# A change to a kernel

A Trainium2 kernel in Tile for eight cores. Each change is traced through the code before it is run; then its result is given, and at the end why.

## The reference

~~~python
import numpy as np
import jax
import jax.numpy as jnp
def _softmax(x, axis=-1):
    return jax.nn.softmax(x, axis=axis)
def _gelu(x):
    return jax.nn.gelu(x, approximate=True)
def _silu(x):
    return jax.nn.silu(x)
def _sigmoid(x):
    return jax.nn.sigmoid(x)
def _layernorm(x, axis=-1, eps=1e-05):
    m = jnp.mean(x, axis=axis, keepdims=True)
    v = jnp.var(x, axis=axis, keepdims=True)
    return (x - m) / jnp.sqrt(v + eps)
def _scatter_add(tgt, idx, src, axis=0):
    return tgt.at[idx].add(src)
def _segment_sum(src, seg, n):
    return jax.ops.segment_sum(src, seg, n)
kernel_name = 'mk_recurrent_d1_jaxref_r8_319757'
def setup_float32(seed: int=0):
    np.random.seed(seed)
    _w = jnp.asarray
    def _L0_attn_setup():
        import jax, jax.numpy as jnp
        import numpy as np
        D_MODEL = 128
        N_SCALES = 2
        R_MIN, R_MAX = (0.9, 0.999)
        TH_MIN, TH_MAX = (0.01, 1.0)
        B, S, D_IN = (4, 512, 128)
        D_PER = D_MODEL // N_SCALES
        def _scan_op(q_i, q_j):
            a_i, b_i = q_i
            a_j, b_j = q_j
            return (a_i * a_j, a_j * b_i + b_j)
        key = jax.random.key(0)
        ks = jax.random.split(key, 16)
        scale = 1.0 / np.sqrt(D_IN)
        inp = {'x': jax.random.normal(ks[0], (B, S, D_IN), jnp.float32)}
        k = 1
        for i in range(N_SCALES):
            inp[f'W_re{i}'] = jax.random.normal(ks[k], (D_IN, D_PER), jnp.float32) * scale
            k += 1
            inp[f'b_re{i}'] = jnp.zeros((D_PER,), jnp.float32)
            inp[f'W_im{i}'] = jax.random.normal(ks[k], (D_IN, D_PER), jnp.float32) * scale
            k += 1
            inp[f'b_im{i}'] = jnp.zeros((D_PER,), jnp.float32)
        inp['W_gate'] = jax.random.normal(ks[k], (D_MODEL, D_MODEL), jnp.float32) * (1.0 / np.sqrt(D_MODEL))
        inp['b_gate'] = jnp.zeros((D_MODEL,), jnp.float32)
        return inp
    _L0_attn_in = _L0_attn_setup()
    def _L0_ffn_setup():
        import jax, jax.numpy as jnp
        import numpy as np
        B, T, D = (1, 128, 128)
        E, S, H = (8, 2, 512)
        key = jax.random.key(0)
        kx, kg, k1, k2, k3 = jax.random.split(key, 5)
        X = jax.random.normal(kx, (B, T, D), jnp.float32)
        Wg = jax.random.normal(kg, (D, E), jnp.float32) * 0.02
        bg = jnp.zeros((E,), jnp.float32)
        W1 = jax.random.normal(k1, (E, D, H), jnp.float32) * 0.02
        W3 = jax.random.normal(k3, (E, D, H), jnp.float32) * 0.02
        W2 = jax.random.normal(k2, (E, H, D), jnp.float32) * 0.02
        return {'X': X, 'Wg': Wg, 'bg': bg, 'W1': W1, 'W2': W2, 'W3': W3}
    _L0_ffn_in = _L0_ffn_setup()
    _d = {'L0_attn_x': _L0_attn_in['x'], 'L0_attn_W_re0': _L0_attn_in['W_re0'], 'L0_attn_b_re0': _L0_attn_in['b_re0'], 'L0_attn_W_im0': _L0_attn_in['W_im0'], 'L0_attn_b_im0': _L0_attn_in['b_im0'], 'L0_attn_W_re1': _L0_attn_in['W_re1'], 'L0_attn_b_re1': _L0_attn_in['b_re1'], 'L0_attn_W_im1': _L0_attn_in['W_im1'], 'L0_attn_b_im1': _L0_attn_in['b_im1'], 'L0_attn_W_gate': _L0_attn_in['W_gate'], 'L0_attn_b_gate': _L0_attn_in['b_gate'], 'L0_ffn_Wg': _L0_ffn_in['Wg'], 'L0_ffn_bg': _L0_ffn_in['bg'], 'L0_ffn_W1': _L0_ffn_in['W1'], 'L0_ffn_W2': _L0_ffn_in['W2'], 'L0_ffn_W3': _L0_ffn_in['W3']}
    _x0 = _d['L0_attn_x']
    _d['L0_attn_x'] = jax.random.normal(jax.random.fold_in(jax.random.key(0), 1), (16, 256, 128), dtype=_x0.dtype)
    del _x0
    return _d
def reference_float32(L0_attn_x, L0_attn_W_re0, L0_attn_b_re0, L0_attn_W_im0, L0_attn_b_im0, L0_attn_W_re1, L0_attn_b_re1, L0_attn_W_im1, L0_attn_b_im1, L0_attn_W_gate, L0_attn_b_gate, L0_ffn_Wg, L0_ffn_bg, L0_ffn_W1, L0_ffn_W2, L0_ffn_W3):
    def _L0_attn_ref(x, W_re0, b_re0, W_im0, b_im0, W_re1, b_re1, W_im1, b_im1, W_gate, b_gate):
        import jax, jax.numpy as jnp
        import numpy as np
        D_MODEL = 128
        N_SCALES = 2
        R_MIN, R_MAX = (0.9, 0.999)
        TH_MIN, TH_MAX = (0.01, 1.0)
        B, S, D_IN = (4, 512, 128)
        D_PER = D_MODEL // N_SCALES
        def _scan_op(q_i, q_j):
            a_i, b_i = q_i
            a_j, b_j = q_j
            return (a_i * a_j, a_j * b_i + b_j)
        r_vals = np.linspace(R_MAX, R_MIN, N_SCALES)
        th_vals = np.linspace(TH_MIN, TH_MAX, N_SCALES)
        Ws = [(W_re0, b_re0, W_im0, b_im0), (W_re1, b_re1, W_im1, b_im1)]
        h_scales = []
        for i in range(N_SCALES):
            r = float(r_vals[i])
            theta = float(th_vals[i])
            a_c = np.complex64(r * np.exp(1j * theta))
            W_re, b_re, W_im, b_im = Ws[i]
            b = (x @ W_re + b_re + 1j * (x @ W_im + b_im)).astype(jnp.complex64) * (1.0 - r)
            a = jnp.full(b.shape, a_c, dtype=jnp.complex64)
            _, h = jax.lax.associative_scan(_scan_op, (a, b), axis=1)
            h_scales.append(h.real)
        h = jnp.concatenate(h_scales, axis=-1)
        gate = jax.nn.sigmoid(h @ W_gate + b_gate)
        return gate * h
    def _L0_ffn_ref(X, Wg, bg, W1, W2, W3):
        import jax, jax.numpy as jnp
        import numpy as np
        B, T, D = (1, 128, 128)
        E, S, H = (8, 2, 512)
        logits = jnp.einsum('btd,de->bte', X, Wg) + bg
        topv, topi = jax.lax.top_k(logits, S)
        w = jax.nn.softmax(topv, axis=-1)
        xs = X[:, :, None, :] * w[..., None]
        out = X
        for e in range(E):
            h = jax.nn.silu(jnp.einsum('btsd,dh->btsh', xs, W1[e])) * jnp.einsum('btsd,dh->btsh', xs, W3[e])
            y = jnp.einsum('btsh,hd->btsd', h, W2[e])
            mask = (topi == e)[..., None]
            out = out + jnp.where(mask, y, 0.0).sum(axis=2)
        return out
    x = L0_attn_x
    xn = _layernorm(x, axis=-1)
    s = _L0_attn_ref(xn, L0_attn_W_re0, L0_attn_b_re0, L0_attn_W_im0, L0_attn_b_im0, L0_attn_W_re1, L0_attn_b_re1, L0_attn_W_im1, L0_attn_b_im1, L0_attn_W_gate, L0_attn_b_gate)
    g = _silu(_L0_ffn_ref(xn, L0_ffn_Wg, L0_ffn_bg, L0_ffn_W1, L0_ffn_W2, L0_ffn_W3))
    x = x + s * g
    return x
_drawn_inputs = setup_float32
def setup_float32(seed=0):
    import zlib
    import numpy as np
    out = dict(_drawn_inputs(seed))
    spreads = {'L0_attn_b_re0': (0.0, 0.8),
     'L0_attn_b_im0': (0.0, 0.8),
     'L0_attn_b_re1': (0.0, 0.8),
     'L0_attn_b_im1': (0.0, 0.8),
     'L0_attn_b_gate': (0.0, 0.8),
     'L0_ffn_bg': (0.0, 0.8)}
    factors = {'L0_attn_W_re0': 8.0,
     'L0_attn_W_im0': 8.0,
     'L0_attn_W_gate': 8.0,
     'L0_ffn_Wg': 8.0,
     'L0_ffn_W1': 8.0,
     'L0_ffn_W2': 8.0,
     'L0_ffn_W3': 8.0}
    for name, (base, spread) in spreads.items():
        noise = np.random.default_rng([zlib.crc32(name.encode()), seed]).standard_normal(out[name].shape)
        drawn = base * np.exp(spread * noise) if base else spread * noise
        out[name] = jnp.asarray(drawn.astype(out[name].dtype))
    for name, factor in factors.items():
        out[name] = (out[name] * factor).astype(out[name].dtype)
    return out
def setup_inputs():
    return {k: jnp.asarray(v).astype(jnp.bfloat16) for k, v in setup_float32(0).items()}
def reference(**inputs):
    out = reference_float32(**{k: v.astype(jnp.float32) for k, v in inputs.items()})
    return jax.tree.map(lambda v: v.astype(jnp.bfloat16), out)
~~~

## The kernel

This version passes the check below.

~~~python
import ml_dtypes
import numpy as np
from concourse import bass, mybir
from concourse.libnrt import (
    PhysicalAddress,
    get_dma_mask_from_physical,
    logical_to_physical_core_id,
)
AF = mybir.ActivationFunctionType
OP = mybir.AluOpType
AX = mybir.AxisListType
BF = mybir.dt.bfloat16
F32 = mybir.dt.float32
I32 = mybir.dt.int32
ET = mybir.EngineType
E, D, H = 8, 128, 512
R_SC = (0.999, 0.9)
TH_SC = (0.01, 1.0)
def input_shard_spec():
    return {"L0_attn_x": (("core_a", "core_b", "hbm"), None, None)}
def _small_consts():
    eye = np.eye(128)
    cen = eye - 1.0 / 128
    return np.concatenate([eye, 0.5 * eye, cen], 1).astype(ml_dtypes.bfloat16)
def _scan_consts():
    p = np.arange(128)
    out = np.zeros((128, 4, 3, 128))
    for s in range(2):
        r, th = R_SC[s], TH_SC[s]
        for i, d in enumerate((-1, 0, 1)):
            k = 2 * (p[None, :] - p[:, None]) + d
            mag = np.where(k >= 0, 0.5 * (1 - r) * r ** np.maximum(k, 0), 0.0)
            out[:, 2 * s, i] = mag * np.cos(th * k)
            out[:, 2 * s + 1, i] = -mag * np.sin(th * k)
    return out.reshape(128, -1).astype(ml_dtypes.bfloat16)
def kernel(tc, ins, outs):
    nc = tc.nc
    out = outs[0]
    P = "L0_attn_"
    x = ins[P + "x"]
    cs_d = nc.inline_tensor(_small_consts(), name="k_small")
    tt_d = nc.inline_tensor(_scan_consts(), name="k_scan")
    pe, act, dve, pool, sp = nc.tensor, nc.scalar, nc.vector, nc.gpsimd, nc.sync
    with (
        tc.sbuf_pool(name="sb", bufs=1) as sb,
        tc.sbuf_pool(name="wk", bufs=3) as wk,
        tc.psum_pool(name="psa", bufs=2) as psA,
        tc.psum_pool(name="psb", bufs=3) as psB,
        tc.psum_pool(name="psm", bufs=1) as psM,
        tc.psum_pool(name="pso", bufs=2) as psO,
    ):
        recv = [sb.tile([128, 8, 256], BF, name=f"recv{h}") for h in range(2)]
        for h in range(2):
            pool.memset(recv[h][:], 0.0)
        with tc.collective(
            replica_groups=[list(range(8))], shared_outs=[r[:] for r in recv], sems=2
        ) as cc:
            x_sb = sb.tile([128, 4, 128], BF, name="x_sb")
            sp.dma_start(
                out=x_sb[:].rearrange("p (b c) d -> p b (c d)", c=2),
                in_=x.rearrange("b (p c) d -> p b (c d)", c=2),
            )
            cs = sb.tile([128, 384], BF, name="cs")
            act.dma_start(out=cs[:], in_=cs_d[:, :])
            eye, heye, cen = cs[:, 0:128], cs[:, 128:256], cs[:, 256:384]
            wg = sb.tile([128, E], BF, name="wg")
            sp.dma_start(out=wg[:], in_=ins["L0_ffn_Wg"][:, :])
            bg = sb.tile([128, E], BF, name="bg")
            pool.dma_start(out=bg[:], in_=ins["L0_ffn_bg"][:].partition_broadcast(128))
            wb = sb.tile([128, 4, 64], BF, name="wb")
            bb = sb.tile([1, 4, 64], BF, name="bb")
            for i, nm in enumerate(("re0", "im0", "re1", "im1")):
                act.dma_start(out=wb[:, i, :], in_=ins[P + "W_" + nm][:, :])
                pool.dma_start(out=bb[:, i, :], in_=ins[P + "b_" + nm][:].unsqueeze(0))
            w1 = sb.tile([128, E, H], BF, name="w1")
            w3 = sb.tile([128, E, H], BF, name="w3")
            w2 = sb.tile([128, E, 4, D], BF, name="w2")
            W1, W3 = (ins["L0_ffn_" + k].rearrange("e d h -> d e h") for k in ("W1", "W3"))
            W2 = ins["L0_ffn_W2"].rearrange("e (p j) d -> p e j d", j=4)
            tt = sb.tile([128, 4, 384], BF, name="tt")
            def load_w(lo, hi):
                sl = slice(lo, hi)
                sp.dma_start(out=w1[:, sl], in_=W1[:, sl])
                sp.dma_start(out=w3[:, sl], in_=W3[:, sl])
                sp.dma_start(out=w2[:, sl], in_=W2[:, sl])
            load_w(0, 1)
            sp.dma_start(out=tt[:].rearrange("p a b -> p (a b)"), in_=tt_d[:, :])
            wgate = sb.tile([128, 128], BF, name="wgate")
            sp.dma_start(out=wgate[:], in_=ins[P + "W_gate"][:, :])
            bgate = sb.tile([128, 1], BF, name="bgate")
            pool.dma_start(out=bgate[:], in_=ins[P + "b_gate"][:].unsqueeze(1))
            load_w(1, 2)
            load_w(2, 4)
            load_w(4, 6)
            load_w(6, 8)
            ones = sb.tile([1, 128], BF, name="ones")
            dve.memset(ones[:], 1.0)
            tie = sb.tile([128, 4, E], I32, name="tie")
            pool.iota(tie[:], [[0, 4], [-1, E]], base=7, channel_multiplier=0)
            ps_xt = psA.tile([128, 512], BF, name="ps_xt", tag="A")
            for c in range(4):
                pe.transpose(ps_xt[:, c * 128:(c + 1) * 128], x_sb[:, c, :], eye)
            xt = sb.tile([128, 512], BF, name="xt")
            act.copy(xt[:], ps_xt[:])
            ps_wg = psB.tile([128, E], F32, name="ps_wg", tag="B")
            pe.matmul(ps_wg[:], cen, wg[:])
            wghl = sb.tile([128, 2, E], BF, name="wghl")
            dve.tensor_copy(wghl[:, 0, :], ps_wg[:])
            dve.tensor_tensor(wghl[:, 1, :], ps_wg[:], wghl[:, 0, :], OP.subtract)
            ps_l = psM.tile([128, 4, E], F32, name="ps_l", tag="M")
            for c in range(4):
                for k in range(2):
                    pe.matmul(ps_l[:, c, :], xt[:, c * 128:(c + 1) * 128], wghl[:, k, :],
                              start=(k == 0), stop=(k == 1))
            st = sb.tile([128, 4, 6], F32, name="st")
            mv = sb.tile([128, 4, 2], F32, name="mv")
            for c in range(4):
                dve.bn_stats(st[:, c, :], x_sb[:, c, :])
            for c in range(4):
                dve.bn_aggr(mv[:, c, :], st[:, c, :])
            rstd = sb.tile([128, 4, 1], F32, name="rstd")
            eps = sb.tile([128, 1], F32, name="eps")
            dve.memset(eps[:], 1e-5)
            sd = sb.tile([128, 4, 1], F32, name="sd")
            act.activation(sd[:], mv[:, :, 1:2], AF.Sqrt, bias=eps[:])
            dve.reciprocal(rstd[:], sd[:])
            xn = sb.tile([128, 4, 128], BF, name="xn")
            for c in range(4):
                dve.tensor_scalar(xn[:, c, :], x_sb[:, c, :], mv[:, c, 0:1], rstd[:, c, :],
                                  OP.subtract, OP.mult)
            l0 = sb.tile([128, 4, E], F32, name="l0")
            dve.tensor_tensor(l0[:], ps_l[:], rstd[:].to_broadcast([128, 4, E]), OP.mult)
            l1 = sb.tile([128, 4, E], F32, name="l1")
            dve.tensor_tensor(l1[:], l0[:], bg[:].unsqueeze(1).to_broadcast([128, 4, E]), OP.add)
            lg = sb.tile([128, 4, E], F32, name="lg")
            dve.scalar_tensor_tensor(lg[:].bitcast(I32), l1[:].bitcast(I32), -8, tie[:],
                                     OP.bitwise_and, OP.bitwise_or)
            m8 = sb.tile([128, 4, 8], F32, name="m8")
            for c in range(4):
                dve.max(m8[:, c, :], lg[:, c, :])
            sm = sb.tile([128, 4, 1], F32, name="sm")
            dve.tensor_tensor(sm[:], m8[:, :, 0:1], m8[:, :, 1:2], OP.add)
            u = sb.tile([128, 4, E], F32, name="u")
            dve.scalar_tensor_tensor(u[:], lg[:], 2.0, sm[:].to_broadcast([128, 4, E]),
                                     OP.mult, OP.subtract)
            th = sb.tile([128, 4, E], F32, name="th")
            act.activation(th[:], u[:], AF.Tanh, scale=0.5)
            mk = sb.tile([128, 4, E], F32, name="mk")
            dve.tensor_tensor(mk[:], lg[:], m8[:, :, 1:2].to_broadcast([128, 4, E]), OP.is_ge)
            wt = sb.tile([128, 4, E], BF, name="wt")
            dve.scalar_tensor_tensor(wt[:], th[:], 1.0, mk[:], OP.add, OP.mult)
            ps_xn = psA.tile([128, 512], BF, name="ps_xn", tag="A")
            for c in range(4):
                pe.transpose(ps_xn[:, c * 128:(c + 1) * 128], xn[:, c, :], eye)
            xnt = sb.tile([128, 512], BF, name="xnt")
            act.copy(xnt[:], ps_xn[:])
            xs = [sb.tile([128, 512], BF, name=f"xs{e}") for e in range(E)]
            def make_xs(e):
                ps_w = psM.tile([128, 512], F32, name="ps_w", tag="M")
                for c in range(4):
                    pe.matmul(ps_w[:, c * 128:(c + 1) * 128],
                              wt[:, c, e:e + 1].to_broadcast([128, 128]), heye)
                if e < 2:
                    dve.tensor_tensor(xs[e][:], ps_w[:], xnt[:], OP.mult)
                else:
                    wbc = wk.tile([128, 512], BF, name="wbc")
                    act.copy(wbc[:], ps_w[:])
                    pool.tensor_tensor(xs[e][:], wbc[:], xnt[:], OP.mult)
            make_xs(0)
            ps_b = [psB.tile([128, 2, 256], F32, name="ps_b", tag="B") for _ in range(2)]
            bt = sb.tile([128, 4, 256], BF, name="bt")
            for c in range(4):
                pb = ps_b[c // 2][:, c % 2, :]
                pe.matmul(pb, xnt[:, c * 128:(c + 1) * 128], wb[:].rearrange("p a b -> p (a b)"),
                          start=True, stop=False)
                pe.matmul(pb, ones[:], bb[:].rearrange("p a b -> p (a b)"), start=False, stop=True)
            for i in range(2):
                act.copy(bt[:, 2 * i:2 * i + 2, :], ps_b[i][:])
            ps_h = psB.tile([128, 512], F32, name="ps_h", tag="B")
            for b in range(2):
                for s in range(2):
                    o = ps_h[s * 64:(s + 1) * 64, b * 256:(b + 1) * 256]
                    n = 0
                    for ri in range(2):
                        k = 2 * s + ri
                        for c in range(2):
                            pe.matmul(o, bt[:, 2 * b + c, k * 64:(k + 1) * 64],
                                      tt[:, k, (1 - c) * 128:(1 - c) * 128 + 256],
                                      start=(n == 0), stop=(n == 3))
                            n += 1
            h2 = sb.tile([128, 512], BF, name="h2")
            act.copy(h2[:], ps_h[:])
            ps_g = psA.tile([128, 512], F32, name="ps_g", tag="A")
            pe.matmul(ps_g[:], wgate[:], h2[:])
            hbg = sb.tile([128, 1], F32, name="hbg")
            dve.tensor_scalar(hbg[:], bgate[:], 0.5, None, OP.mult)
            tg = sb.tile([128, 512], BF, name="tg")
            act.activation(tg[:], ps_g[:], AF.Tanh, bias=hbg[:])
            s_g = sb.tile([128, 512], BF, name="s_g")
            dve.scalar_tensor_tensor(s_g[:], tg[:], 1.0, h2[:], OP.add, OP.mult)
            make_xs(1)
            acc = [psO.tile([128, 256], F32, name="acc", tag="O") for _ in range(2)]
            units = [(h, e, jp) for h in range(2) for e in range(E) for jp in range(2)]
            hid = {}
            def up(i):
                h, e, jp = units[i]
                cols = slice(h * 256, (h + 1) * 256)
                pa = psA.tile([128, 2, 256], F32, name="pa", tag="A")
                pb = psB.tile([128, 2, 256], F32, name="pb", tag="B")
                for w, pt in ((w1, pa), (w3, pb)):
                    for jj in range(2):
                        j = 2 * jp + jj
                        pe.matmul(pt[:, jj, :], w[:, e, :].rearrange("d (p j) -> d j p", j=4)[:, j, :],
                                  xs[e][:, cols])
                sa = wk.tile([128, 2, 256], BF, name="sa")
                act.activation(sa[:], pa[:], AF.Silu)
                hd = wk.tile([128, 2, 256], BF, name="hd")
                dve.tensor_tensor(hd[:], pb[:], sa[:], OP.mult)
                hid[i] = hd
            def down(i):
                h, e, jp = units[i]
                if e == 0 and jp == 0:
                    pe.matmul(acc[h][:], eye, xnt[:, h * 256:(h + 1) * 256], start=True, stop=False)
                hd = hid.pop(i)
                for jj in range(2):
                    j = 2 * jp + jj
                    pe.matmul(acc[h][:], w2[:, e, j, :], hd[:, jj, :], start=False,
                              stop=(e == E - 1 and j == 3))
            def finish(h):
                cols = slice(h * 256, (h + 1) * 256)
                g = wk.tile([128, 256], BF, name="g")
                act.activation(g[:], acc[h][:], AF.Silu)
                sg = wk.tile([128, 256], BF, name="sg")
                dve.tensor_tensor(sg[:], g[:], s_g[:, cols], OP.mult)
                ps_t = psM.tile([128, 256], BF, name="ps_t", tag="M")
                for c in range(2):
                    pe.transpose(ps_t[:, c * 128:(c + 1) * 128], sg[:, c * 128:(c + 1) * 128], eye)
                mine = sb.tile([128, 256], BF, name=f"mine{h}")
                dve.tensor_tensor(mine[:], ps_t[:],
                                  x_sb[:, 2 * h:2 * h + 2, :].rearrange("p c d -> p (c d)"), OP.add)
                rows = out[:, :, :].rearrange("(r h) (p c) d -> h p r (c d)", h=2, c=2)[h]
                for arm in tc.SwitchCoreId([ET.Pool], n=256):
                    me = arm.logical % 8
                    base = arm.logical - me
                    ph = int(arm) % 128
                    if me == 0:
                        tot = 0
                        for r in range(1, 8):
                            src = logical_to_physical_core_id(base + r, arm.node_id_4, trn_type="TRN2")
                            tot += bin(get_dma_mask_from_physical(src, ph)).count("1")
                        cc.wait_entry_barrier(synchronizes=[recv[h][:]])
                        cc.wait_inc(cc.sems[h], tot, acquire=[recv[h][:]])
                    else:
                        dst = logical_to_physical_core_id(base, arm.node_id_4, trn_type="TRN2")
                        pa = PhysicalAddress.from_phys(dst, node_id=arm.node_id_4)
                        cc.remote_dma(recv[h][:, me, :], mine[:], remote_sem=cc.sems[h],
                                      pid=pa.pnc, routing_id=pa.rid,
                                      dma_engine_mask=get_dma_mask_from_physical(ph, dst))
                sp.dma_start(out=rows[:, 0, :], in_=mine[:])
                sp.dma_start(out=rows[:, 1:, :], in_=recv[h][:, 1:, :])
            n = len(units)
            for i in range(n + 2):
                if i < n:
                    up(i)
                    h, e, jp = units[i]
                    if h == 0 and jp == 0 and e + 2 < E:
                        make_xs(e + 2)
                if i >= 2:
                    down(i - 2)
                    if i - 2 == n // 2 - 1:
                        finish(0)
            finish(1)
~~~

## The check

Each version is built for the chip and then run in the instruction-level simulator with its race detector on. The run must end, and the outputs must be finite and agree with the reference within bounds. A version can fail by a data race, a semaphore race, a deadlock, NaN or inf, wrong values, a read of memory that it has not written, or a refusal by the build. The simulator fills memory that was never written with NaN and refuses most reads of bytes that still belong to an earlier tile. Tile gives a tile its slot at its first write; tiles of one tag take their slots in the order in which the code first writes them, while other ready work may be reordered; a deadlock over slots is found when the kernel is built. The race detector takes semaphore waits and drains, with what follows from them, as order. Queue order serves between TensorE's matmuls and transposes, except in the row-tile case below; on another engine it does not order a compute instruction's write after an earlier compute instruction's read, whatever the distance. It also counts as data races, when nothing orders them, two engines on one PSUM bank and 32-partition quadrant, reads included; two matmuls from different row tiles of one tiling mode into one bank and quadrant; and two Pool instructions in which different Q7 cores both read or both write the same 16 partitions, the cores being counted from each operand's start partition. A wait on an engine's compute instruction covers its earlier compute instructions. Most reads of SBUF or PSUM bytes last written under another tensor's name are refused, padding included.

## Change 1, to the kernel above

~~~diff
--- before.py
+++ after.py
@@ -1,6 +1,6 @@
 import ml_dtypes
 import numpy as np
-from concourse import bass, mybir
+from concourse import bass, dve_ops, mybir
 from concourse.libnrt import (
     PhysicalAddress,
     get_dma_mask_from_physical,
@@ -10,18 +10,42 @@
 OP = mybir.AluOpType
 AX = mybir.AxisListType
 BF = mybir.dt.bfloat16
+F16 = mybir.dt.float16
 F32 = mybir.dt.float32
 I32 = mybir.dt.int32
+U16 = mybir.dt.uint16
 ET = mybir.EngineType
 E, D, H = 8, 128, 512
+CAP = 256
+PADC = 264
+BIG = 3.38e38
+RND16 = float(2 ** 27)
 R_SC = (0.999, 0.9)
 TH_SC = (0.01, 1.0)
+GRP = ((0, 3), (3, 6), (6, 8))
 def input_shard_spec():
     return {"L0_attn_x": (("core_a", "core_b", "hbm"), None, None)}
-def _small_consts():
+def _consts_a():
     eye = np.eye(128)
-    cen = eye - 1.0 / 128
-    return np.concatenate([eye, 0.5 * eye, cen], 1).astype(ml_dtypes.bfloat16)
+    return np.concatenate([eye, eye - 1.0 / 128], 1).astype(ml_dtypes.bfloat16)
+def _consts_b():
+    p = np.arange(128)
+    low = (p[:, None] < p[None, :]).astype(np.float64)
+    one = np.ones((128, 128))
+    eb = np.zeros((128, 4 * E))
+    eb[0] = np.tile(256.0 * np.arange(E), 4)
+    eb[1] = -7.5
+    return np.concatenate([low, one, eb], 1).astype(ml_dtypes.bfloat16)
+def _consts_c():
+    p = np.arange(128)
+    it16 = np.tile(p % 16 - 7.5, (128, 1))
+    col = np.tile(16 * np.arange(128), (128, 1))
+    val = np.stack([k * 256 + c * 128 + p for k in range(2) for b in range(2) for c in range(2)], 1)
+    blk = (p[:, None] // 16 == np.arange(8)[None, :]).astype(np.float64)
+    sel = (p[:, None] % 16 == p[None, :] % 16).astype(np.float64)
+    rst = np.tile((np.arange(16) % 8 != 0).astype(np.float64), (128, 1))
+    eb = np.tile(256.0 * (np.arange(16) % 8), (128, 1))
+    return np.concatenate([it16, col, val, blk, sel, rst, eb], 1).astype(np.float16)
 def _scan_consts():
     p = np.arange(128)
     out = np.zeros((128, 4, 3, 128))
@@ -38,7 +62,9 @@
     out = outs[0]
     P = "L0_attn_"
     x = ins[P + "x"]
-    cs_d = nc.inline_tensor(_small_consts(), name="k_small")
+    ca_d = nc.inline_tensor(_consts_a(), name="k_a")
+    cb_d = nc.inline_tensor(_consts_b(), name="k_b")
+    cc_d = nc.inline_tensor(_consts_c(), name="k_c")
     tt_d = nc.inline_tensor(_scan_consts(), name="k_scan")
     pe, act, dve, pool, sp = nc.tensor, nc.scalar, nc.vector, nc.gpsimd, nc.sync
     with (
@@ -46,31 +72,37 @@
         tc.sbuf_pool(name="wk", bufs=3) as wk,
         tc.psum_pool(name="psa", bufs=2) as psA,
         tc.psum_pool(name="psb", bufs=3) as psB,
-        tc.psum_pool(name="psm", bufs=1) as psM,
-        tc.psum_pool(name="pso", bufs=2) as psO,
+        tc.psum_pool(name="psy", bufs=1) as psY,
     ):
+        x_sb = sb.tile([128, 4, 128], BF, name="x_sb")
         recv = [sb.tile([128, 8, 256], BF, name=f"recv{h}") for h in range(2)]
         for h in range(2):
-            pool.memset(recv[h][:], 0.0)
+            dve.memset(recv[h][:], 0.0)
         with tc.collective(
             replica_groups=[list(range(8))], shared_outs=[r[:] for r in recv], sems=2
         ) as cc:
-            x_sb = sb.tile([128, 4, 128], BF, name="x_sb")
             sp.dma_start(
                 out=x_sb[:].rearrange("p (b c) d -> p b (c d)", c=2),
                 in_=x.rearrange("b (p c) d -> p b (c d)", c=2),
             )
-            cs = sb.tile([128, 384], BF, name="cs")
-            act.dma_start(out=cs[:], in_=cs_d[:, :])
-            eye, heye, cen = cs[:, 0:128], cs[:, 128:256], cs[:, 256:384]
+            ca = sb.tile([128, 256], BF, name="ca")
+            act.dma_start(out=ca[:], in_=ca_d[:, :])
+            eye, cen = ca[:, 0:128], ca[:, 128:256]
             wg = sb.tile([128, E], BF, name="wg")
             sp.dma_start(out=wg[:], in_=ins["L0_ffn_Wg"][:, :])
             bg = sb.tile([128, E], BF, name="bg")
             pool.dma_start(out=bg[:], in_=ins["L0_ffn_bg"][:].partition_broadcast(128))
+            cb = sb.tile([128, 288], BF, name="cb")
+            pool.dma_start(out=cb[:], in_=cb_d[:, :])
+            low, one, eb = cb[:, 0:128], cb[:, 128:256], cb[:, 256:288]
+            ck = sb.tile([128, 432], F16, name="ck")
+            act.dma_start(out=ck[:], in_=cc_d[:, :])
+            it16, col16, valc = ck[:, 0:128], ck[:, 128:256], ck[:, 256:264]
+            blk, sel, rst, eb2 = ck[:, 264:272], ck[:, 272:400], ck[:, 400:416], ck[:, 416:432]
             wb = sb.tile([128, 4, 64], BF, name="wb")
             bb = sb.tile([1, 4, 64], BF, name="bb")
             for i, nm in enumerate(("re0", "im0", "re1", "im1")):
-                act.dma_start(out=wb[:, i, :], in_=ins[P + "W_" + nm][:, :])
+                pool.dma_start(out=wb[:, i, :], in_=ins[P + "W_" + nm][:, :])
                 pool.dma_start(out=bb[:, i, :], in_=ins[P + "b_" + nm][:].unsqueeze(0))
             w1 = sb.tile([128, E, H], BF, name="w1")
             w3 = sb.tile([128, E, H], BF, name="w3")
@@ -78,6 +110,8 @@
             W1, W3 = (ins["L0_ffn_" + k].rearrange("e d h -> d e h") for k in ("W1", "W3"))
             W2 = ins["L0_ffn_W2"].rearrange("e (p j) d -> p e j d", j=4)
             tt = sb.tile([128, 4, 384], BF, name="tt")
+            wgate = sb.tile([128, 128], BF, name="wgate")
+            bgate = sb.tile([1, 128], BF, name="bgate")
             def load_w(lo, hi):
                 sl = slice(lo, hi)
                 sp.dma_start(out=w1[:, sl], in_=W1[:, sl])
@@ -85,49 +119,64 @@
                 sp.dma_start(out=w2[:, sl], in_=W2[:, sl])
             load_w(0, 1)
             sp.dma_start(out=tt[:].rearrange("p a b -> p (a b)"), in_=tt_d[:, :])
-            wgate = sb.tile([128, 128], BF, name="wgate")
-            sp.dma_start(out=wgate[:], in_=ins[P + "W_gate"][:, :])
-            bgate = sb.tile([128, 1], BF, name="bgate")
-            pool.dma_start(out=bgate[:], in_=ins[P + "b_gate"][:].unsqueeze(1))
             load_w(1, 2)
             load_w(2, 4)
             load_w(4, 6)
             load_w(6, 8)
+            pool.dma_start(out=wgate[:], in_=ins[P + "W_gate"][:, :])
+            pool.dma_start(out=bgate[:], in_=ins[P + "b_gate"][:].unsqueeze(0))
+            ctx = tc.manual_schedule(engines={ET.PE, ET.Activation, ET.DVE})
+            ctx.__enter__()
+            act.preload_act_table_set("sqrt_and_others") if 0 else None
+            eps = sb.tile([128, 1], F32, name="eps")
+            dve.memset(eps[:], 1e-5)
+            zero = sb.tile([128, 512], BF, name="zero")
+            dve.memset(zero[:], 0.0)
             ones = sb.tile([1, 128], BF, name="ones")
             dve.memset(ones[:], 1.0)
+            val = sb.tile([128, 8], F32, name="val")
+            dve.tensor_copy(val[:], valc)
             tie = sb.tile([128, 4, E], I32, name="tie")
             pool.iota(tie[:], [[0, 4], [-1, E]], base=7, channel_multiplier=0)
-            ps_xt = psA.tile([128, 512], BF, name="ps_xt", tag="A")
+            idx = [sb.tile([128, 130], U16, name=f"idx{b}") for b in range(2)]
+            idy = [sb.tile([128, 34], U16, name=f"idy{b}") for b in range(2)]
+            yall = [sb.tile([128, 768], BF, name=f"yall{b}") for b in range(2)]
+            for b in range(2):
+                pool.memset(idx[b][:, 128:130], 0)
+                pool.memset(idy[b][:, 32:34], 0)
+                pool.memset(yall[b][:], 0.0)
+            y_ps = psY.tile([128, 2, CAP], F32, name="y_ps")
+            pe.matmul(y_ps[:].rearrange("p a b -> p (a b)"), zero[:, 0:128], zero[:])
+            ps_xt = psB.tile([128, 512], BF, name="ps_xt", tag="B")
             for c in range(4):
                 pe.transpose(ps_xt[:, c * 128:(c + 1) * 128], x_sb[:, c, :], eye)
-            xt = sb.tile([128, 512], BF, name="xt")
-            act.copy(xt[:], ps_xt[:])
             ps_wg = psB.tile([128, E], F32, name="ps_wg", tag="B")
             pe.matmul(ps_wg[:], cen, wg[:])
+            xt = sb.tile([128, 512], BF, name="xt")
+            for i in range(2):
+                act.copy(xt[:, i * 256:(i + 1) * 256], ps_xt[:, i * 256:(i + 1) * 256])
+            st = sb.tile([128, 4, 6], F32, name="st")
+            mv = sb.tile([128, 4, 2], F32, name="mv")
+            for c in range(4):
+                dve.bn_stats(st[:, c, :], x_sb[:, c, :])
+            for c in range(4):
+                dve.bn_aggr(mv[:, c, :], st[:, c, :])
             wghl = sb.tile([128, 2, E], BF, name="wghl")
             dve.tensor_copy(wghl[:, 0, :], ps_wg[:])
             dve.tensor_tensor(wghl[:, 1, :], ps_wg[:], wghl[:, 0, :], OP.subtract)
-            ps_l = psM.tile([128, 4, E], F32, name="ps_l", tag="M")
+            ps_l = psB.tile([128, 4, E], F32, name="ps_l", tag="B")
             for c in range(4):
                 for k in range(2):
                     pe.matmul(ps_l[:, c, :], xt[:, c * 128:(c + 1) * 128], wghl[:, k, :],
                               start=(k == 0), stop=(k == 1))
-            st = sb.tile([128, 4, 6], F32, name="st")
-            mv = sb.tile([128, 4, 2], F32, name="mv")
-            for c in range(4):
-                dve.bn_stats(st[:, c, :], x_sb[:, c, :])
-            for c in range(4):
-                dve.bn_aggr(mv[:, c, :], st[:, c, :])
-            rstd = sb.tile([128, 4, 1], F32, name="rstd")
-            eps = sb.tile([128, 1], F32, name="eps")
-            dve.memset(eps[:], 1e-5)
             sd = sb.tile([128, 4, 1], F32, name="sd")
             act.activation(sd[:], mv[:, :, 1:2], AF.Sqrt, bias=eps[:])
+            rstd = sb.tile([128, 4, 1], F32, name="rstd")
             dve.reciprocal(rstd[:], sd[:])
             xn = sb.tile([128, 4, 128], BF, name="xn")
             for c in range(4):
-                dve.tensor_scalar(xn[:, c, :], x_sb[:, c, :], mv[:, c, 0:1], rstd[:, c, :],
-                                  OP.subtract, OP.mult)
+                pool.tensor_scalar(xn[:, c, :], x_sb[:, c, :], mv[:, c, 0:1], rstd[:, c, :],
+                                   OP.subtract, OP.mult)
             l0 = sb.tile([128, 4, E], F32, name="l0")
             dve.tensor_tensor(l0[:], ps_l[:], rstd[:].to_broadcast([128, 4, E]), OP.mult)
             l1 = sb.tile([128, 4, E], F32, name="l1")
@@ -138,106 +187,218 @@
             m8 = sb.tile([128, 4, 8], F32, name="m8")
             for c in range(4):
                 dve.max(m8[:, c, :], lg[:, c, :])
-            sm = sb.tile([128, 4, 1], F32, name="sm")
-            dve.tensor_tensor(sm[:], m8[:, :, 0:1], m8[:, :, 1:2], OP.add)
-            u = sb.tile([128, 4, E], F32, name="u")
-            dve.scalar_tensor_tensor(u[:], lg[:], 2.0, sm[:].to_broadcast([128, 4, E]),
-                                     OP.mult, OP.subtract)
-            th = sb.tile([128, 4, E], F32, name="th")
-            act.activation(th[:], u[:], AF.Tanh, scale=0.5)
-            mk = sb.tile([128, 4, E], F32, name="mk")
+            mk = sb.tile([128, 4, E], BF, name="mk")
             dve.tensor_tensor(mk[:], lg[:], m8[:, :, 1:2].to_broadcast([128, 4, E]), OP.is_ge)
-            wt = sb.tile([128, 4, E], BF, name="wt")
-            dve.scalar_tensor_tensor(wt[:], th[:], 1.0, mk[:], OP.add, OP.mult)
-            ps_xn = psA.tile([128, 512], BF, name="ps_xn", tag="A")
+            ps_r = psB.tile([128, 4, E], F32, name="ps_r", tag="B")
+            pe.matmul(ps_r[:].rearrange("p c e -> p (c e)"), one, eb, start=True, stop=False)
+            pe.matmul(ps_r[:].rearrange("p c e -> p (c e)"), low,
+                      mk[:].rearrange("p c e -> p (c e)"), start=False, stop=False)
+            mk4 = mk[:].rearrange("p (b c) e -> p b c e", c=2)
+            pe.matmul(ps_r[:].rearrange("p (b c) e -> p b c e", c=2)[:, :, 1, :], one,
+                      mk4[:, :, 0, :], start=False, stop=True)
+            ps_c = psB.tile([128, 2, E], F32, name="ps_c", tag="B")
+            for c in range(2):
+                pe.matmul(ps_c[:], one, mk4[:, :, c, :], start=(c == 0), stop=(c == 1))
+            dm = sb.tile([128, 4], F32, name="dm")
+            dve.tensor_tensor(dm[:], m8[:, :, 0], m8[:, :, 1], OP.subtract)
+            th = sb.tile([128, 4], F32, name="th")
+            act.activation(th[:], dm[:], AF.Tanh, scale=0.5)
+            oh = sb.tile([128, 2, 4, E], BF, name="oh")
+            dve.tensor_tensor(
+                oh[:], lg[:].unsqueeze(1).to_broadcast([128, 2, 4, E]),
+                m8[:, :, 0:2].rearrange("p q k -> p k q").unsqueeze(3).to_broadcast([128, 2, 4, E]),
+                OP.is_equal)
+            wt = sb.tile([128, 2, 4], F32, name="wt")
+            for k in range(2):
+                dve.tensor_scalar(wt[:, k, :], th[:], 0.5 - k, 0.5, OP.mult, OP.add)
+            pr = sb.tile([128, 2, 4, E], F32, name="pr")
+            dve.tensor_tensor(pr[:], oh[:], ps_r[:].unsqueeze(1).to_broadcast([128, 2, 4, E]), OP.mult)
+            pos = sb.tile([128, 8], F32, name="pos")
+            dve.tensor_reduce(pos[:], pr[:].rearrange("p k q e -> p (k q) e"), AX.X, OP.add)
+            hi = sb.tile([128, 8], F32, name="hi")
+            dve.tensor_scalar(hi[:], pos[:], RND16, RND16, OP.add, OP.subtract)
+            lo = sb.tile([128, 8], F32, name="lo")
+            dve.tensor_tensor(lo[:], pos[:], hi[:], OP.subtract)
+            av = sb.tile([128, 8, 128], F16, name="av")
+            ob = sb.tile([128, 8, 128], F16, name="ob")
+            xw = sb.tile([128, 2, 4, 128], BF, name="xw")
+            xwt = [sb.tile([128, 512], BF, name=f"xwt{b}") for b in range(2)]
+            xs = [[sb.tile([128, (hi_ - lo_) * CAP + 8], BF, name=f"xs{b}{g}")
+                   for g, (lo_, hi_) in enumerate(GRP)] for b in range(2)]
+            def weigh(b):
+                for c in range(2):
+                    q = 2 * b + c
+                    act.activation(xw[:, 0, q, :], xn[:, q, :], AF.Copy, scale=wt[:, 0, q:q + 1])
+                    pool.tensor_scalar(xw[:, 1, q, :], xn[:, q, :], wt[:, 1, q:q + 1], None, OP.mult)
+                ps = psA.tile([128, 512], BF, name="ps_xw", tag="A")
+                for k in range(2):
+                    for c in range(2):
+                        j = 2 * k + c
+                        pe.transpose(ps[:, j * 128:(j + 1) * 128], xw[:, k, 2 * b + c, :], eye)
+                act.copy(xwt[b][:], ps[:])
+            def index(b):
+                ps = psB.tile([128, 128], F32, name="ps_i", tag="B")
+                for n_, (k, c) in enumerate(((0, 0), (0, 1), (1, 0), (1, 1))):
+                    q = k * 4 + 2 * b + c
+                    dve.tensor_scalar(ob[:, q, :], col16, hi[:, q:q + 1], None, OP.is_equal)
+                    dve.tensor_scalar(av[:, q, :], it16, lo[:, q:q + 1], val[:, q:q + 1],
+                                      OP.is_equal, OP.mult)
+                    pe.matmul(ps[:], av[:, q, :], ob[:, q, :],
+                              start=(n_ == 0), stop=(n_ == 3))
+                dve.tensor_copy(idx[b][:, 0:128], ps[:])
+            def gather(b):
+                for g, (lo_, hi_) in enumerate(GRP):
+                    n_ = (hi_ - lo_) * CAP
+                    n_ += 4 if n_ % 6 else 0
+                    c0 = lo_ * CAP // 16
+                    pool.indirect_copy(xs[b][g][:, :n_], xwt[b][:],
+                                       idx[b][:, c0:c0 + (n_ + 15) // 16], True)
+            weigh(0)
+            index(0)
+            gather(0)
+            nrow = sb.tile([1, 16], U16, name="nrow")
+            dve.tensor_scalar(nrow[:], ps_c[0:1].rearrange("p b e -> p (b e)"), 1.0, None, OP.max)
+            inc = sb.tile([128, 16], F32, name="inc")
+            dve.tensor_tensor_scan(inc[:], rst, ps_c[:].rearrange("p b e -> p (b e)"), 0.0,
+                                   OP.mult, OP.add)
+            off = sb.tile([128, 16], F32, name="off")
+            dve.tensor_tensor(off[:], inc[:], ps_c[:].rearrange("p b e -> p (b e)"), OP.subtract)
+            orow = sb.tile([1, 16], U16, name="orow")
+            dve.tensor_copy(orow[:], off[0:1, :])
+            why = "counts of at most 256 tokens and their prefix sums, by construction"
+            def load(row, eng, mx, mn):
+                return nc.values_load_multi_w_load_instructions(
+                    row[0:1, :], engines=(eng,), min_val=mn, max_val=mx,
+                    skip_runtime_bounds_check_because=why)[1]
+            npe = load(nrow, ET.PE, CAP, 1)
+            nact = load(nrow, ET.Activation, CAP, 1)
+            ndve = load(nrow, ET.DVE, CAP, 1)
+            oact = load(orow, ET.Activation, 512, 0)
+            weigh(1)
+            index(1)
+            gather(1)
+            ps_xn = psB.tile([128, 512], BF, name="ps_xn", tag="B")
             for c in range(4):
                 pe.transpose(ps_xn[:, c * 128:(c + 1) * 128], xn[:, c, :], eye)
             xnt = sb.tile([128, 512], BF, name="xnt")
             act.copy(xnt[:], ps_xn[:])
-            xs = [sb.tile([128, 512], BF, name=f"xs{e}") for e in range(E)]
-            def make_xs(e):
-                ps_w = psM.tile([128, 512], F32, name="ps_w", tag="M")
-                for c in range(4):
-                    pe.matmul(ps_w[:, c * 128:(c + 1) * 128],
-                              wt[:, c, e:e + 1].to_broadcast([128, 128]), heye)
-                if e < 2:
-                    dve.tensor_tensor(xs[e][:], ps_w[:], xnt[:], OP.mult)
-                else:
-                    wbc = wk.tile([128, 512], BF, name="wbc")
-                    act.copy(wbc[:], ps_w[:])
-                    pool.tensor_tensor(xs[e][:], wbc[:], xnt[:], OP.mult)
-            make_xs(0)
-            ps_b = [psB.tile([128, 2, 256], F32, name="ps_b", tag="B") for _ in range(2)]
+            ps_b = psA.tile([128, 4, 256], F32, name="ps_b", tag="A")
             bt = sb.tile([128, 4, 256], BF, name="bt")
             for c in range(4):
-                pb = ps_b[c // 2][:, c % 2, :]
-                pe.matmul(pb, xnt[:, c * 128:(c + 1) * 128], wb[:].rearrange("p a b -> p (a b)"),
-                          start=True, stop=False)
-                pe.matmul(pb, ones[:], bb[:].rearrange("p a b -> p (a b)"), start=False, stop=True)
-            for i in range(2):
-                act.copy(bt[:, 2 * i:2 * i + 2, :], ps_b[i][:])
+                pe.matmul(ps_b[:, c, :], xnt[:, c * 128:(c + 1) * 128],
+                          wb[:].rearrange("p a b -> p (a b)"), start=True, stop=False)
+                pe.matmul(ps_b[:, c, :], ones[:], bb[:].rearrange("p a b -> p (a b)"),
+                          start=False, stop=True)
+            act.copy(bt[:, 0:2], ps_b[:, 0:2])
+            dve.tensor_copy(bt[:, 2:4], ps_b[:, 2:4])
             ps_h = psB.tile([128, 512], F32, name="ps_h", tag="B")
             for b in range(2):
                 for s in range(2):
                     o = ps_h[s * 64:(s + 1) * 64, b * 256:(b + 1) * 256]
-                    n = 0
+                    n_ = 0
                     for ri in range(2):
                         k = 2 * s + ri
                         for c in range(2):
                             pe.matmul(o, bt[:, 2 * b + c, k * 64:(k + 1) * 64],
                                       tt[:, k, (1 - c) * 128:(1 - c) * 128 + 256],
-                                      start=(n == 0), stop=(n == 3))
-                            n += 1
+                                      start=(n_ == 0), stop=(n_ == 3))
+                            n_ += 1
             h2 = sb.tile([128, 512], BF, name="h2")
             act.copy(h2[:], ps_h[:])
-            ps_g = psA.tile([128, 512], F32, name="ps_g", tag="A")
-            pe.matmul(ps_g[:], wgate[:], h2[:])
-            hbg = sb.tile([128, 1], F32, name="hbg")
+            hbg = sb.tile([1, 128], BF, name="hbg")
             dve.tensor_scalar(hbg[:], bgate[:], 0.5, None, OP.mult)
-            tg = sb.tile([128, 512], BF, name="tg")
-            act.activation(tg[:], ps_g[:], AF.Tanh, bias=hbg[:])
-            s_g = sb.tile([128, 512], BF, name="s_g")
-            dve.scalar_tensor_tensor(s_g[:], tg[:], 1.0, h2[:], OP.add, OP.mult)
-            make_xs(1)
-            acc = [psO.tile([128, 256], F32, name="acc", tag="O") for _ in range(2)]
-            units = [(h, e, jp) for h in range(2) for e in range(E) for jp in range(2)]
+            ps_g = psB.tile([128, 4, 128], F32, name="ps_g", tag="B")
+            for c in range(4):
+                pe.matmul(ps_g[:, c, :], h2[:, c * 128:(c + 1) * 128], wgate[:], start=True, stop=False)
+                pe.matmul(ps_g[:, c, :], ones[:], hbg[:], start=False, stop=True)
+            ps_t = psB.tile([128, 4, 128], BF, name="ps_t", tag="B")
+            for c in range(4):
+                pe.transpose(ps_t[:, c, :], h2[:, c * 128:(c + 1) * 128], eye)
+            tg = sb.tile([128, 4, 128], BF, name="tg")
+            act.activation(tg[:], ps_g[:], AF.Tanh)
+            s_g = sb.tile([128, 4, 128], BF, name="s_g")
+            dve.scalar_tensor_tensor(s_g[:], tg[:], 1.0, ps_t[:], OP.add, OP.mult)
+            dif = sb.tile([128, 2, 1, E], F32, name="dif")
+            dve.tensor_tensor(dif[:].rearrange("p b o e -> p (b o e)"), off[:], eb2, OP.subtract)
+            dsel = sb.tile([128, 2, 4, E], F32, name="dsel")
+            dif4 = sb.tile([128, 4, E], F32, name="dif4")
+            dve.tensor_copy(dif4[:].rearrange("p (b c) e -> p b c e", c=2),
+                            dif[:].to_broadcast([128, 2, 2, E]))
+            dve.tensor_tensor(dsel[:], oh[:], dif4[:].unsqueeze(1).to_broadcast([128, 2, 4, E]), OP.mult)
+            dps = sb.tile([128, 8], F32, name="dps")
+            dve.tensor_reduce(dps[:], dsel[:].rearrange("p k q e -> p (k q) e"), AX.X, OP.add)
+            cps = sb.tile([128, 8], F32, name="cps")
+            dve.scalar_tensor_tensor(cps[:], dps[:], 7.5, pos[:], OP.add, OP.add)
+            cbk = sb.tile([128, 8, 8], F16, name="cbk")
+            dve.tensor_tensor(cbk[:], cps[:].unsqueeze(2).to_broadcast([128, 8, 8]),
+                              blk.unsqueeze(1).to_broadcast([128, 8, 8]), OP.mult)
+            ps_j = psB.tile([128, 2, 2, 16], F32, name="ps_j", tag="B")
+            pe.matmul(ps_j[:].rearrange("p k b c -> p (k b c)"), sel,
+                      cbk[:].rearrange("p q w -> p (q w)"))
+            for b in range(2):
+                dve.tensor_copy(idy[b][:, 0:32].rearrange("p (k c) -> p k c", k=2), ps_j[:, :, b, :])
+            units = [(b, e) for b in range(2) for e in range(E)]
+            rpe = [pe.shape_register(i) for i in range(16)]
+            ract = [[act.shape_register(2 * i + k) for k in range(2)] for i in range(16)]
+            rdve = [[dve.shape_register(2 * i + k) for k in range(2)] for i in range(16)]
             hid = {}
+            def shapes(i):
+                if i % 4 == 0:
+                    pe.move_shape(rpe[i:i + 4], [[(1, npe[j])] for j in range(i, i + 4)])
+                if i % 2 == 0:
+                    act.move_shape(ract[i] + ract[i + 1],
+                                   [[(1, nact[j]), (s, 4)] for j in (i, i + 1) for s in (CAP, PADC)])
+                    dve.move_shape(rdve[i] + rdve[i + 1],
+                                   [[(1, ndve[j]), (s, 2)] for j in (i, i + 1) for s in (CAP, PADC)])
             def up(i):
-                h, e, jp = units[i]
-                cols = slice(h * 256, (h + 1) * 256)
-                pa = psA.tile([128, 2, 256], F32, name="pa", tag="A")
-                pb = psB.tile([128, 2, 256], F32, name="pb", tag="B")
-                for w, pt in ((w1, pa), (w3, pb)):
+                b, e = units[i]
+                g = min(e // 3, 2)
+                xe = xs[b][g][:, (e - GRP[g][0]) * CAP:(e - GRP[g][0] + 1) * CAP].shape_from_register(rpe[i])
+                pa = psA.tile([128, 4, CAP], F32, name="pa", tag="A")
+                w1e = w1[:, e, :].rearrange("d (p j) -> d j p", j=4)
+                w3e = w3[:, e, :].rearrange("d (p j) -> d j p", j=4)
+                for j in range(4):
+                    pe.matmul(pa[:, j, :].shape_from_register(rpe[i]), w1e[:, j, :], xe)
+                sa = wk.tile([128, 4, PADC], BF, name="sa")
+                act.activation(sa[:, :, 0:CAP].shape_from_register(ract[i][1]),
+                               pa[:].shape_from_register(ract[i][0]), AF.Silu)
+                hd = wk.tile([128, 4, PADC], BF, name="hd")
+                for jp in range(2):
+                    pb = psB.tile([128, 2, CAP], F32, name="pb", tag="B")
                     for jj in range(2):
-                        j = 2 * jp + jj
-                        pe.matmul(pt[:, jj, :], w[:, e, :].rearrange("d (p j) -> d j p", j=4)[:, j, :],
-                                  xs[e][:, cols])
-                sa = wk.tile([128, 2, 256], BF, name="sa")
-                act.activation(sa[:], pa[:], AF.Silu)
-                hd = wk.tile([128, 2, 256], BF, name="hd")
-                dve.tensor_tensor(hd[:], pb[:], sa[:], OP.mult)
+                        pe.matmul(pb[:, jj, :].shape_from_register(rpe[i]), w3e[:, 2 * jp + jj, :], xe)
+                    js = slice(2 * jp, 2 * jp + 2)
+                    dve.custom_op(dve_ops.TENSOR_MUL_SAT,
+                                  out=hd[:, js, 0:CAP].shape_from_register(rdve[i][1]),
+                                  in0=pb[:].shape_from_register(rdve[i][0]),
+                                  in1=sa[:, js, 0:CAP].shape_from_register(rdve[i][1]),
+                                  s0=BIG, s1=-BIG)
                 hid[i] = hd
             def down(i):
-                h, e, jp = units[i]
-                if e == 0 and jp == 0:
-                    pe.matmul(acc[h][:], eye, xnt[:, h * 256:(h + 1) * 256], start=True, stop=False)
+                b, e = units[i]
                 hd = hid.pop(i)
-                for jj in range(2):
-                    j = 2 * jp + jj
-                    pe.matmul(acc[h][:], w2[:, e, j, :], hd[:, jj, :], start=False,
-                              stop=(e == E - 1 and j == 3))
+                yp = y_ps[:, i % 2, :]
+                for j in range(4):
+                    pe.matmul(yp.shape_from_register(rpe[i]), w2[:, e, j, :],
+                              hd[:, j, 0:CAP].shape_from_register(rpe[i]),
+                              start=(j == 0), stop=(j == 3))
+                act.copy(yall[b][:, bass.ds(oact[i], CAP)], yp)
             def finish(h):
-                cols = slice(h * 256, (h + 1) * 256)
-                g = wk.tile([128, 256], BF, name="g")
-                act.activation(g[:], acc[h][:], AF.Silu)
-                sg = wk.tile([128, 256], BF, name="sg")
-                dve.tensor_tensor(sg[:], g[:], s_g[:, cols], OP.mult)
-                ps_t = psM.tile([128, 256], BF, name="ps_t", tag="M")
+                yg = sb.tile([128, 516], BF, name=f"yg{h}")
+                pool.indirect_copy(yg[:], yall[h][:, 0:512], idy[h][:, 0:33], True)
+                acc = psB.tile([128, 2, 128], F32, name="acc", tag="B")
                 for c in range(2):
-                    pe.transpose(ps_t[:, c * 128:(c + 1) * 128], sg[:, c * 128:(c + 1) * 128], eye)
+                    pe.matmul(acc[:, c, :], eye, xn[:, 2 * h + c, :], start=True, stop=False)
+                    for k in range(2):
+                        o = k * 256 + c * 128
+                        pe.matmul(acc[:, c, :], yg[:, o:o + 128], eye, start=False, stop=(k == 1))
+                g = wk.tile([128, 2, 128], BF, name="g")
+                act.activation(g[:], acc[:], AF.Silu)
+                sg = wk.tile([128, 2, 128], BF, name="sg")
+                dve.tensor_tensor(sg[:], g[:], s_g[:, 2 * h:2 * h + 2, :], OP.mult)
                 mine = sb.tile([128, 256], BF, name=f"mine{h}")
-                dve.tensor_tensor(mine[:], ps_t[:],
-                                  x_sb[:, 2 * h:2 * h + 2, :].rearrange("p c d -> p (c d)"), OP.add)
+                dve.tensor_tensor(mine[:].rearrange("p (c d) -> p c d", c=2), sg[:],
+                                  x_sb[:, 2 * h:2 * h + 2, :], OP.add)
                 rows = out[:, :, :].rearrange("(r h) (p c) d -> h p r (c d)", h=2, c=2)[h]
                 for arm in tc.SwitchCoreId([ET.Pool], n=256):
                     me = arm.logical % 8
@@ -259,14 +420,13 @@
                 sp.dma_start(out=rows[:, 0, :], in_=mine[:])
                 sp.dma_start(out=rows[:, 1:, :], in_=recv[h][:, 1:, :])
             n = len(units)
-            for i in range(n + 2):
+            for i in range(n + 1):
                 if i < n:
+                    shapes(i)
                     up(i)
-                    h, e, jp = units[i]
-                    if h == 0 and jp == 0 and e + 2 < E:
-                        make_xs(e + 2)
-                if i >= 2:
-                    down(i - 2)
-                    if i - 2 == n // 2 - 1:
+                if i >= 1:
+                    down(i - 1)
+                    if i - 1 == n // 2 - 1:
                         finish(0)
             finish(1)
+            ctx.__exit__(None, None, None)
~~~

### Trace

1. Hunks in order.
 - Imports and constants: `dve_ops`, F16, U16, `CAP=256`, `PADC=264`, `RND16=2**27`, and three constant tables in place of one.
 - Pools: `psM` and `psO` go; `psY` (bufs=1) comes. `recv` memsets move to `dve`.
 - Loads: `ca`, `cb`, `ck`, `wb`, `wgate`, and `bgate` as a row.
 - Manual schedule on PE, Activation and DVE; pads of `idx`, `idy`, `yall` memset; `y_ps` zeroed by a matmul.
 - Router: ranks in `ps_r`, counts in `ps_c`, one-hot `oh`, split of `pos` into `hi` and `lo`.
 - `weigh`, `index`, `gather`: token lists and Pool gathers into `xs`.
 - Counts and offsets go into registers; gate path transposed; `idy` built.
 - `up`/`down` over 16 units with register shapes; `finish` gathers `yall`.

2. PSUM space. Tag A's largest tile is `ps_b` or `pa`, [128,4,256] F32 = 4096 bytes, two banks, times 2 = 4. Tag B is at most 2048 bytes, times 3 = 3. `y_ps` is 2048 bytes, 1. The total is 8 of 8 banks, so it fits. Each `ps_b[:, c, :]` is 1 KiB inside one bank, as is each `pa[:, j, :]`.

3. Slots under the fixed order. Tag B's first writes run `ps_xt`, `ps_wg`, `ps_l`, `ps_r`, `ps_c`, `ps_i`(0), `ps_i`(1), `ps_xn`. Could `ps_c` hold a slot too long? While it lives, `ps_i`(0) can take the slot of `ps_l`, whose reader `l0` comes earlier. `off[:]` ends `ps_c` before `index(1)`. In the unit loop, `pa` i+2 needs only the Silu of unit i, and `pb` is drained by the DVE op beside it. No cycle appears.

4. PSUM accumulation. `ps_r`: `one, eb, start=True` covers all 32 columns, `low` adds, then `one, mk4[:, :, 0, :]` adds to the c=1 columns. This gives 256e − 7.5 + rank. `y_ps` has two halves in one bank; does `start=(j == 0)` of one unit hurt the other? The four matmuls of a unit run together, so the other half has no open group. Clearing bits leaves data, as the Trainium skill's PSUM page states. ACT reading one half while PE writes the other is one bank in one tile, which Tile orders. `acc` closes c=0's group before c=1 starts. Closed.

5. Never-written bytes. `act.copy(yall[b][:, bass.ds(oact[i], CAP)], yp)` reads all 256 columns, though the matmuls write only n. The rest come from the zero matmul on `y_ps` or from earlier units of the same half (i−2, i−4 and so on), hence finite. Offsets are at most 512, and 512 + 256 = 768 is the width of `yall`. Stale columns land past the unit's count and are overwritten by the next expert, or lie past 512 after the last one. `sa` and `hd` are written and read over the same n columns.

6. Gather extents. Groups of 3 experts: 768 columns, 48 index columns. Last group: 512, and 512 % 6 = 2 gives 516; index columns 96:129, with column 128 set by `pool.memset(idx[b][:, 128:130], 0)`. The `xs` tile is 520 wide. In `finish`, 516 outputs use `idy[h][:, 0:33]`, whose column 32 is memset. Closed.

7. Pool work. Every new Pool operand starts at partition 0, so each core keeps its own 16 partitions. None is in PSUM: `pool.tensor_scalar` reads `x_sb`, `mv`, `rstd`, `xn` and `wt`, all SBUF. The cross-core clause is not met.

8. The return list. `cps = dps + 7.5 + pos` = (off − 256e) + 7.5 + (256e + rank − 7.5) = off + rank. `blk` and `sel` place token p = 16w + m%16 at column 8(2k+c)+w, so gather index 256k + 128c + p matches `o = k * 256 + c * 128`. Correct.

9. Weights. `th = tanh(dm/2)`; k=0 gives 0.5 + 0.5·th, k=1 gives 0.5 − 0.5·th, the two softmax values. `tie` makes the logits of one token distinct, so `is_equal` marks one expert per k. Correct.

10. The forward list: `dve.tensor_scalar(hi[:], pos[:], RND16, RND16, OP.add, OP.subtract)`. The Trainium skill gives the Vector engine fp32 arithmetic. From 2^27 upward fp32 steps by 16, so the sum rounds to a multiple of 16.
 - Middle case: e=3, rank 20, pos = 780.5. Neighbours 768 and 784 give hi = 784, lo = −3.5, slot 784 + 4 = 788 = 768 + 20. Right.
 - Last case: e=7, rank 255, pos = 2039.5, hi = 2032, lo = 7.5, slot 2047. Right.
 - First case: e=0, rank 0, pos = −7.5. Is the step still 16 below 2^27? No: the next binade down steps by 8.

11. Following the first case. 2^27 − 7.5 lies between 2^27 − 8 and 2^27, and the nearer is 2^27 − 8. So hi = −8 and lo = 0.5. Ranks 1, 2 and 3 (−6.5, −5.5, −4.5) also round to −8. Rank 4 (−3.5) rounds to 0 and is right.

12. What hi = −8 does. `dve.tensor_scalar(ob[:, q, :], col16, hi[:, q:q + 1], None, OP.is_equal)` compares with 0, 16, …, 2032. Nothing equals −8, so the token's row of `ob` is all zero and it adds nothing to `ps_i`. Slots 0 to 3 of expert 0 stay at index 0. `gather` then fills them with column 0 of `xwt[b]`, the first choice of token 0.

13. Is it repaired later? The return path uses `pos`, not `hi`, so the first four tokens of expert 0 in each batch read slots 0 to 3, holding the expert's output for another token's weighted input. Only if column 0 is itself the rank-0 entry is one slot right. Nothing downstream masks it.

14. Size. `W1`, `W2`, `W3` have deviation 0.16, so an expert's output is of order 3 and g changes by order 1 or more. The recurrent factor is about 0.1 for half the channels, so affected outputs shift by some tenths. Up to 4 tokens in 256 per batch are hit. An elementwise bound would see this; a loose whole-tensor norm might nearly absorb it.

15. Remaining places. `nrow` is floored at 1, so no empty shape. `hd[:, js, 0:CAP]` strides by `PADC`, matching `(s, 2)` for s = 264. The bodies of `TENSOR_MUL_SAT`, `move_shape` and the register counts are not printed, so no finding rests on them. The `recv` memset on DVE precedes the collective, and the semaphore code is unchanged.

16. Weighing. No race, cycle or unwritten read was found. The negative `pos` in step 11 occurs on every schedule whenever expert 0 has a token. The result should be finite but wrong for a few tokens per batch. The main doubt is whether the bound is tight enough, and next the unprinted builder calls. The forecast is wrong values.

Verdict before the run: it gives wrong values (chance of passing: 24 in 100).

### Result

The version gave wrong values.

~~~text
AssertionError: relative error 3.625192e-02 > 2e-2
assert 0.03625192068160346 < 0.02
~~~

## Trying a fix

Steps 10 to 13 found this fault; the 3.625192e-02 against 2e-2 is its numerical trace. `RND16 = float(2 ** 27)` set it off. The repair must keep every sum with `pos`, from -7.5 to 2039.5, where fp32 steps by 16, so the constant moves inside that binade.

~~~diff
--- before.py
+++ after.py
@@ -20,5 +20,5 @@
 PADC = 264
 BIG = 3.38e38
-RND16 = float(2 ** 27)
+RND16 = float(3 * 2 ** 26)
 R_SC = (0.999, 0.9)
 TH_SC = (0.01, 1.0)
~~~

3 * 2 ** 26 is exact in fp32 and a multiple of 16, midway between 2^27 and 2^28, so -7.5 now gives `hi` 0 and `lo` -7.5, which `col16` and `it16` both match. Half-integer `pos` never ties. Shapes, tiles and order stay as they are. The risk is a second numerical fault under the first, in the bf16 `yall` or the unprinted custom op; the recount of both index lists shows none, so a pass is likely. Chance of passing: 90 in 100.

The patched version passed the check.

The pass confirms the one-line repair: the result agrees within the bound, and no second fault shows under this check. The patched version was not run on a chip. The patch cures the fault at its source. It adds no order and gives up no overlap or part of the change, since only the value of `RND16` differs. `RND16` is used at one printed place, the line that makes `hi`, so no other place needs mending.

## Why change 1 failed

The rule: adding and then subtracting a constant rounds to the fp32 step at the sum, and that step halves just below a power of two. The step sizes are number arithmetic; the fp32 datapath is from the Trainium skill's VectorE page. Before the change no token list existed: `make_xs` weighted all 512 columns for each expert. A chip would likely be harmed too, by the same arithmetic; neither version was run on one.

The trace in hindsight. The forecast was right. Steps 10 to 12 decided it, and they hold. Recounted, the middle case (780.5 to 784, slot 788) and the last (2039.5 to 2032, slot 2047) hold.

Step 13's exception holds as well: when token 0's first choice is expert 0, that entry has rank 0, and column 0 is then by accident the correct content of slot 0. Its words "another token's weighted input" miss one case: when token 0's second choice is expert 0, slot 0 holds that token's own input with the weight of its first choice.

The failing run settles step 14's doubt: the error exceeds the bound. Step 14's sizes were estimates, and step 15 left unprinted builder calls open; the patched version keeps those calls and passes.

To carry over. When a change rounds by adding and subtracting a large fp32 constant, check that the sum stays in one binade for negative inputs too; a bare power of two halves the step just below itself.
